# A change to a kernel

A Trainium2 kernel in raw Bass. Each change is traced through the code before it is run; then its result is given, and at the end why.

## The inputs

From the reference program:

~~~python
kernel_name = 'mk_flamingo_gated_d2_seqx_r4_3dc5e5'
~~~

The reference program's inputs, by name, type and shape:

~~~text
x: float32 [8, 256, 512]
ctx_2048: float32 [8, 256, 512]
_lenS2: int32 [8]
g_xattn: float32 [2]
g_ffn: float32 [2]
L0_ffn_gate_w: float32 [512, 32]
L0_ffn_w_gate: float32 [32, 512, 192]
L0_ffn_w_up: float32 [32, 512, 192]
L0_ffn_w_down: float32 [32, 192, 512]
L1_xattn_w_q: float32 [512, 512]
L1_xattn_b_q: float32 [512]
L1_xattn_w_k: float32 [512, 512]
L1_xattn_b_k: float32 [512]
L1_xattn_w_v: float32 [512, 512]
L1_xattn_b_v: float32 [512]
L1_xattn_w_k_img: float32 [512, 512]
L1_xattn_b_k_img: float32 [512]
L1_xattn_w_v_img: float32 [512, 512]
L1_xattn_b_v_img: float32 [512]
L1_xattn_w_o: float32 [512, 512]
L1_xattn_b_o: float32 [512]
L1_xattn_g_q: float32 [512]
L1_xattn_g_k: float32 [512]
L1_xattn_g_k_img: float32 [512]
L1_ffn_weight: float32 [512, 512]
L1_ffn_bias: float32 [512]
~~~

## The kernel

This version passes the check below. Parts that the changes do not touch are left out, as marked.

~~~python
import numpy as np
from contextlib import ExitStack
import concourse.bass as bass
from concourse import mybir
F32 = mybir.dt.float32
F16 = mybir.dt.float16
BF16 = mybir.dt.bfloat16
I32 = mybir.dt.int32
ALU = mybir.AluOpType
ACT = mybir.ActivationFunctionType
AX = mybir.AxisListType.X
P = 128
B, S, H = 8, 256, 512
T = B * S
QT = S // P
HC = H // P
NH, D = 16, 32
E, FI, TOPK = 32, 192, 8
CAP = 2 * (T * TOPK // E)
TPE = CAP // P
BPE = T // P
NONE = E * BPE
MT = T * TOPK // P + E
ROW = H + E
GU = 2 * FI
WEXP = HC * GU + 2 * H
NR, NW, NY = 2, 4, 4
AHEAD = 4
SENT = 6
LAST_ADDS = 4
BY_ACT = (1, 3, 5)
CLEAR = 8
LN_EPS, RMS_EPS, TERN_EPS = 1e-5, 1e-6, 1e-10
MASKED = -1e30
SC_N = 2.0**10
SC_C = 2.0**8
SC_W = 2.0**8
SC_Q, SC_K = 2.0**4, 2.0**11
SC_H = 2.0**6
SC_A = 2.0**8
ROUND = 1.5 * 2.0**23
ORDER = (2, 3, 0, 1)
STEPS = QT * NH // 2
class Chain:
    def __init__(self, eng, sem, per_batch):
        self.eng, self.sem, self.per = eng, sem, per_batch
        self.base, self.n = 0, 0
    def batch(self, b):
        self.base, self.n = b * self.per, 0
    def mark(self, ins):
        ins.then_inc(self.sem, 1)
        self.n += 1
    def settle(self):
        self.eng.wait_ge(self.sem, self.base + self.n)
    def link(self, ins):
        self.mark(ins)
        self.settle()
    def end(self, name):
        assert self.n == self.per, (name, self.n, self.per)
def broadcast_rows(ap, n):
    return bass.AP(ap.tensor, ap.offset, [[0, n], [1, ap.shape[-1]]])
def rep(ap, n, at):
    dims = [list(d) for d in ap.ap]
    dims.insert(at, [0, n])
    return bass.AP(ap.tensor, ap.offset, dims)
def keep_warm(nc, bank, id16, n):
    for _ in range(n):
        nc.tensor.matmul(bank[:, :], id16[:], rep(id16[:], 4, 1), start=True, stop=True)
class Batch:
    def __init__(self, n, par, half):
        self.n, self.par, self.half = n, par, half
    def next(self):
        return Batch(self.n + 1, 1 - self.par, self.half + self.par)
    def prev(self):
        return Batch(self.n - 1, 1 - self.par, self.half - (1 - self.par))
def over_batches(first, body, last):
    first(Batch(0, 0, 0))
    for n in range(1, B - 1):
        body(Batch(n, n % 2, n // 2))
    last(Batch(B - 1, 1, (B - 1) // 2))
ORDER_PREP0 = ["ln", "c", "S0", "S1", "xn", "S2", "S3", "q", "S4", "S5", "S6", "S7"]
ORDER_POST0 = ["o0", "m0", "o1", "m1", "pw", "n0", "x0", "n1", "x1", "y0", "y1", "z0", "z1", "g", "ra", "rb", "ex"]
ORDER_POST0 += ["rc", "pos", "rd", "re", "rf", "rg"]
# ... lines 84 to 105 left out
        9: ["<P4", "<S2"], 10: ["S3", "P5"], 12: ["S4", "S5"], 13: ["S6", "S7"], 15: ["v"]},
    act={0: ["sc"], 1: ["T0"], 2: ["T1"], 4: ["sx"], 5: ["P0"], 6: ["P1", "T2"], 7: ["k0", "T3"], 8: ["k1", "P3"],
         9: ["P4"], 10: ["k2"], 11: ["k3"]},
    pool={5: ["xc"], 7: ["P1"], 11: ["P4"]},
    dve={0: ["sc"], 2: ["P0"], 4: ["xc", "P1", "xn"], 6: ["sx", "P2"], 7: ["k0", "P3"], 8: ["k1", "S0", "S1"],
         9: ["P4", "S2"], 10: ["S3", "r", "k2"], 11: ["P5"], 12: ["k3", "S4", "S5"], 13: ["S6", "S7"]})
POST1 = dict(
    pe={0: ["a0"], 1: ["a1"], 5: ["<c0", "c1"], 6: ["d0"], 8: ["d1"], 13: ["<g0", "g1"], 14: ["<h0"], 15: ["h1"]},
    act={1: ["b0"], 4: ["b1", "c0"], 5: ["c1"], 11: ["f0"], 13: ["f1", "g0", "g1"]},
    pool={10: ["d1"]},
    dve={0: ["a0"], 1: ["a1"], 3: ["b0"], 5: ["b1"], 7: ["d0"], 9: ["d1"], 11: ["e"], 12: ["f0"], 13: ["f1"],
         14: ["h0"], 15: ["h1"]})
POST_LAST1 = dict(
    pe={0: ["a0"], 1: ["a1"], 3: ["<c0", "c1"], 4: ["d0"], 5: ["d1"], 8: ["<g0", "g1"], 9: ["<h0", "h1"]},
    act={1: ["b0"], 2: ["b1"], 3: ["c0", "c1"], 7: ["f0", "f1"], 8: ["g0", "g1"]},
    pool={5: ["d1"]},
    dve={0: ["a0"], 1: ["a1"], 2: ["b0", "b1"], 4: ["d0"], 5: ["d1"], 6: ["e"], 7: ["f0", "f1"], 9: ["h0"], 10: ["h1"]})
FIRST_HALF = dict(
    pe={9: ["a0"], 12: ["<c0"], 13: ["<d0"]},
    act={11: ["b0"], 12: ["c0"]},
    pool={14: ["d0"]},
    dve={10: ["a0"], 11: ["b0"], 14: ["d0"]})
SECOND_HALF = dict(pe=["a1", "g0", "c1", "h0", "d1", "g1", "h1"], act=["f0", "b1", "g0", "c1", "f1", "g1"], pool=["d1"],
                   dve=["e0", "a1", "f0", "b1", "h0", "d1", "e1", "f1", "h1"])
IDLE_IN, IDLE_BEHIND = {4: 5}, {3: 5, 4: 2, 9: 5, 10: 2}
TABLES = dict(PREP0=PREP0, POST0=POST0, PREP1=PREP1, POST1=POST1)
def pieces(table, s):
    return [piece.lstrip("<") for piece in table.get(s, [])]
def in_order(table, order):
    found = [piece for s in table for piece in pieces(table, s)]
    return [piece for piece in order if piece in found]
def side_work(prep, post, do_prep, do_post):
    def side(s, early):
        todo = [(do_prep, piece) for piece in prep.get(s, [])]
        todo[1:1] = [(do_post, piece) for piece in post.get(s, [])]
        for do, piece in todo:
            if piece.startswith("<") == early:
                do(piece.lstrip("<"))
    return side
class Attention:
    def __init__(self, nc, sb, sem, bank, tag, causal, scale, v, id32, id16, idb, maskb):
        self.nc, self.causal, self.scale, self.v = nc, causal, scale, v
        self.id32, self.id16, self.idb, self.maskb = id32, id16, idb, maskb
        self.pS, self.pT, self.pO = bank[0:2], (bank[2:4] if causal else (bank[2],)), bank[4]
        self.banks = (bank[5], bank[7 if causal else 3])
        self.parts = sb(tag + "parts", [P, 2 * QT, NH, 4, D], F16)
        self.stack = sb(tag + "stack", [P, 2, 2, NH, S], F16)
        self.nmax = sb(tag + "nmax", [P, 4, 2])
        self.bias = sb(tag + "bias", [P, 4, 2])
        self.probs = sb(tag + "probs", [P, 2, 2, S])
        self.probsT = sb(tag + "probsT", [P, 2, 4 * P])
        self.sums = sb(tag + "sums", [P, 2, QT, NH])
        self.outT = sb(tag + "outT", [P, 2, QT, H])
        self.hi_ready, self.parts_ready = sem(tag + "hi_ready"), sem(tag + "parts_ready")
        self.stack_ps, self.stack_ready, self.stack_by_act = sem(tag + "stack_ps"), sem(tag + "stack_ready"), sem(tag + "stack_by_act")
        self.scores_made, self.max_made, self.bias_made = sem(tag + "scores"), sem(tag + "max"), sem(tag + "bias_s")
        self.probs_made, self.turned, self.probsT_made = sem(tag + "probs_s"), sem(tag + "turned"), sem(tag + "probsT_s")
        self.out_made, self.out_read = sem(tag + "out_made"), sem(tag + "out_read")
    def copied(self, n, k):
        if not self.causal:
            return self.stack_ready, 8 * n + k + 2
        if k in BY_ACT:
            return self.stack_by_act, len(BY_ACT) * n + BY_ACT.index(k) + 1
        rest = [i for i in range(8) if i not in BY_ACT]
        return self.stack_ready, len(rest) * n + rest.index(k) + 2
    def wait_stack(self, eng, n):
        eng.wait_ge(*self.copied(n, 5))
        eng.wait_ge(*self.copied(n, 7))
    def nk_of(self, s):
        return P if self.causal and s < STEPS // 2 else S
    def pe_scores(self, b, s):
        qt, nk = s // (STEPS // 2), self.nk_of(s)
        for u in range(2):
            h = 2 * (s % (STEPS // 2)) + u
            o = self.pS[s % 2][:, u * S : u * S + nk]
            last = self.nc.tensor.matmul(o, self.stack[:, b.par, 0, h, qt * P : (qt + 1) * P],
                                    self.stack[:, b.par, 1, h, 0:nk], start=True, stop=not self.causal)
            if self.causal:
                last = self.nc.tensor.matmul(self.pS[s % 2][:, u * S + qt * P : u * S + (qt + 1) * P], self.idb[:], self.maskb[:],
                                        start=False, stop=True)
        last.then_inc(self.scores_made, 1)
    def pe_pv(self, pe, b, s):
        qt, j = s // (STEPS // 2), s % (STEPS // 2)
        nkt = self.nk_of(s) // P
        pe.wait_ge(self.probsT_made, STEPS * b.n + s + 1)
        if j == 0:
            pe.wait_ge(self.out_read, 2 * b.n + qt + 1)
        for u in range(2):
            h = 2 * j + u
            r, g = h % 4, h // 4
            for kt in range(nkt):
                last = self.nc.tensor.matmul(self.pO[D * r : D * r + D, g * P : (g + 1) * P], self.v[:, b.par, kt, D * h : D * h + D],
                                        self.probsT[:, s % 2, (2 * kt + u) * P : (2 * kt + u + 1) * P],
                                        start=kt == 0, stop=kt == nkt - 1)
        if j == STEPS // 2 - 1:
            last.then_inc(self.out_made, 1)
    def pe_step(self, pe, b, s, more, before=True, between=None):
        nkt = self.nk_of(s) // P
        pe.wait_ge(self.probs_made, STEPS * b.n + s + 1)
        if s + 2 < STEPS:
            self.pe_scores(b, s + 2)
        elif more:
            if s + 2 == STEPS:
                self.wait_stack(pe, b.next().n)
            self.pe_scores(b.next(), s + 2 - STEPS)
        if len(self.pT) == 1 and not (isinstance(b.n, int) and b.n == 0 and s == 0):
            pe.wait_ge(self.probsT_made, STEPS * b.n + s)
        for kt in range(nkt):
            for u in range(2):
                last = self.nc.tensor.transpose(self.pT[s % len(self.pT)][:, (2 * kt + u) * P : (2 * kt + u + 1) * P],
                                           self.probs[:, s % 2, u, kt * P : (kt + 1) * P], self.id32[:])
        last.then_inc(self.turned, 1)
        if between:
            between()
        if s > 0:
            self.pe_pv(pe, b, s - 1)
        elif before:
            self.pe_pv(pe, b.prev(), STEPS - 1)
    def act_exp(self, act, b, s):
        qt, nk = s // (STEPS // 2), self.nk_of(s)
        act.wait_ge(self.bias_made, STEPS * b.n + s + 1)
        for u in range(2):
            h = 2 * (s % (STEPS // 2)) + u
            last = self.nc.scalar.activation(self.probs[:, s % 2, u, 0:nk], self.pS[s % 2][:, u * S : u * S + nk], ACT.Exp,
                                        bias=self.bias[:, s % 4, u : u + 1], scale=self.scale,
                                        accum_out=self.sums[:, b.par, qt, h : h + 1])
        last.then_inc(self.probs_made, 1)
    def act_step(self, act, b, s, more):
        if s + 1 < STEPS:
            self.act_exp(act, b, s + 1)
        elif more:
            self.act_exp(act, b.next(), 0)
        w = self.nk_of(s) // P * 2 * P
        act.wait_ge(self.turned, STEPS * b.n + s + 1)
        self.nc.scalar.activation(self.probsT[:, s % 2, 0:w], self.pT[s % len(self.pT)][:, 0:w], ACT.Copy).then_inc(self.probsT_made, 1)
        if self.causal and s == STEPS // 2:
            self.act_out(act, b, 0)
        if self.causal and s == 0 and b.n > 0:
            self.act_out(act, b.prev(), 1)
    def act_out(self, act, b, t):
        act.wait_ge(self.out_made, 2 * b.n + t + 1)
        self.nc.scalar.activation(self.outT[:, b.par, t, :], self.pO[:, :], ACT.Copy).then_inc(self.out_read, 1)
    def act_stack(self, act, b, k):
        j = ORDER[k // 2]
        act.wait_ge(self.stack_ps, 8 * b.n + k + 9)
        self.nc.scalar.activation(self.stack[:, b.par, j // QT, 8 * (k % 2) : 8 * (k % 2) + 8, (j % QT) * P : (j % QT + 1) * P],
                                  self.banks[k % len(self.banks)][:, :].bitcast(F16).rearrange("p (h q) -> p h q", h=8), ACT.Copy).then_inc(self.stack_by_act, 1)
    def dve_max(self, dve, b, s):
        nk = self.nk_of(s)
        dve.wait_ge(self.scores_made, STEPS * b.n + s + 1)
        v = self.pS[s % 2][:, :].rearrange("p (u k) -> p u k", u=2)[:, :, 0:nk]
        self.nc.vector.tensor_reduce(self.nmax[:, s % 4, :], v, AX, ALU.max).then_inc(self.max_made, 1)
        dve.wait_ge(self.max_made, STEPS * b.n + s + 1)
        self.nc.vector.tensor_scalar(self.bias[:, s % 4, :], self.nmax[:, s % 4, :], -self.scale, None, ALU.mult).then_inc(self.bias_made, 1)
    def dve_step(self, dve, b, s, more, before=True):
        if s + 2 < STEPS:
            self.dve_max(dve, b, s + 2)
        elif more:
            self.dve_max(dve, b.next(), s + 2 - STEPS)
        if s == STEPS // 2 and not self.causal:
            self.dve_out(dve, b, 0)
        if s == 0 and before and not self.causal:
            self.dve_out(dve, b.prev(), 1)
    def dve_out(self, dve, b, t):
        dve.wait_ge(self.out_made, 2 * b.n + t + 1)
        self.nc.vector.tensor_copy(self.outT[:, b.par, t, :], self.pO[:, :]).then_inc(self.out_read, 1)
    def part(self, j, which):
        return self.parts[:, j, :, which * (2 if j < QT else 1), :]
    def act_hi(self, act, b, i, src, scale):
        act.wait_ge(self.stack_ps, 8 * b.n + 2 * i + 2)
        self.nc.scalar.activation(self.part(ORDER[i], 0), src.rearrange("p (h d) -> p h d", d=D), ACT.Copy, scale=scale)\
          .then_inc(self.hi_ready, 1)
    def dve_lo(self, dve, b, i, src, scale, chain):
        j = ORDER[i]
        dve.wait_ge(self.hi_ready, 4 * b.n + i + 1)
        chain.link(self.nc.vector.scalar_tensor_tensor(self.part(j, 1), src.rearrange("p (h d) -> p h d", d=D), scale,
                                                       self.part(j, 0), ALU.mult, ALU.subtract))
        if j < QT:
            dup, of = self.parts[:, j, :, 1:4:2, :], self.parts[:, j, :, 0:4:2, :]
        else:
            dup, of = self.parts[:, j, :, 2:4, :], self.parts[:, j, :, 0:2, :]
        self.nc.vector.tensor_copy(dup, of).then_inc(self.parts_ready, 1)
    def pe_stack(self, pe, b, k):
        j = ORDER[k // 2]
        pe.wait_ge(self.parts_ready, 4 * b.n + k // 2 + 1)
        n, before = b.n - (k < 2), (k - 2) % 8
        if n >= 0:
            pe.wait_ge(*self.copied(n, before))
        o = self.banks[k % len(self.banks)][:, :].bitcast(F16)
        for u in range(8):
            last = self.nc.tensor.transpose(o[:, u * P : (u + 1) * P],
                                            self.parts[:, j, 8 * (k % 2) + u, :, :].rearrange("p a d -> p (a d)"), self.id16[:])
        last.then_inc(self.stack_ps, 1)
    def dve_stack(self, dve, b, k):
        j = ORDER[k // 2]
        dve.wait_ge(self.stack_ps, 8 * b.n + k + 9)
        self.nc.vector.tensor_copy(self.stack[:, b.par, j // QT, 8 * (k % 2) : 8 * (k % 2) + 8, (j % QT) * P : (j % QT + 1) * P],
                                   self.banks[k % len(self.banks)][:, :].bitcast(F16).rearrange("p (h q) -> p h q", h=8)).then_inc(self.stack_ready, 1)
class Shared:
    def __init__(self, nc, es):
        def sb(name, shape, dt=F32):
            return es.enter_context(nc.sbuf_tensor(name, shape, dt))
        def dram(name, shape, dt=F32):
            return nc.dram_tensor(name, shape, dt, kind="Internal").ap()
# ... lines 310 to 326 left out
        self.bank = [es.enter_context(nc.psum_tensor(f"bank{i}", [P, 512], F32)) for i in range(8)]
# ... lines 328 to 334 left out
        self.vecs_in, self.ctx_in = es.enter_context(nc.semaphore("vecs_in")), es.enter_context(nc.semaphore("ctx_in"))
        self.y_added = [es.enter_context(nc.semaphore(f"y_added{t}")) for t in range(QT)]
        self.y_out = [es.enter_context(nc.semaphore(f"y_out{i}")) for i in range(NY)]
        self.odd_added = [es.enter_context(nc.semaphore(f"odd_added{t}")) for t in range(QT)]
    def gather(self, nc, to, n, t, k, add):
        ix = bass.IndirectOffsetOnAxis(ap=self.slot_ix[:, QT * n + t, k : k + 1], axis=0)
        if add:
            return nc.gpsimd.indirect_dma_start(to, None, self.y_tiles[0 : (MT + 1 - k) * P, :], ix, compute_op=ALU.add)
        return nc.gpsimd.indirect_dma_start(to, None, self.y_tiles[0 : (MT + 1 - k) * P, :], ix)
# ... lines 344 to 356 left out
    def add_rows(self, nc, pool, n, i):
        turn, t = divmod(i, QT)
        done = TOPK * n + turn - TOPK // 2
        pool.wait_ge(self.y_added[t], 16 * done)
        self.gather(nc, self.xs[:, QT * n + t, :], n, t, TOPK - 1 - turn, True).then_inc(self.y_added[t], 16)
class Plan:
    def __init__(self, nc, es):
        def sb(name, shape, dt=F32):
            return es.enter_context(nc.sbuf_tensor(name, shape, dt))
        def sem(name):
            return es.enter_context(nc.semaphore(name))
# ... lines 368 to 391 left out
    def send_last(self, nc, shared, i):
        k, t = TOPK - 1 - i // QT, i % QT
        nc.gpsimd.indirect_dma_start(shared.x_slots, bass.IndirectOffsetOnAxis(ap=shared.slot_ix[:, QT * (B - 1) + t, k : k + 1], axis=0),
                                     shared.xe[:, (B - 1) % 2, t, :], None,
                                     bounds_check=NONE * P - 1, oob_is_err=False).then_inc(self.last_sent[k], 16)
    def clear(self, sp, shared, e):
        row = sp.value_load(self.t_free[0:1, e : e + 1], min_val=0, max_val=NONE * P)
        sp.dma_start(shared.x_slots[bass.ds(row, P), :], shared.blank[:, :]).then_inc(self.cleared[e // 4], 16)
def layer0(nc, shared, plan, proj, x, ctx, g_xattn, g_ffn, gate_w, w_experts, mats, ternary):
    es = ExitStack()
    with es:
        def sb(name, shape, dt=F32):
            return es.enter_context(nc.sbuf_tensor(name, shape, dt))
        def sem(name):
            return es.enter_context(nc.semaphore(name))
        def sems(name, n):
            return [sem(f"{name}{i}") for i in range(n)]
# ... lines 409 to 455 left out
        N_CONST, FIRST_SEND = 21, 10
        stage = at.parts[:, :, :, :, :].rearrange("p j h a d -> p (j h a d)").bitcast(F32)[:, 0 : HC * H]
        bX, bGU, bHT = bank[0:2], bank[2:4], bank[4:6]
        TAB_FREE, TAB_X, TAB_DVE, TAB_MOVE = 1, 19, 29, 33
        PREP, POST = TABLES["PREP0"], TABLES["POST0"]
        READ, COPIED = ["o0", "o1", "g", "pos"], ["x0", "x1"]
        M_POST = 6
        def pe_prep0(pe, b, piece):
            at.pe_stack(pe, b, int(piece[1]))
        def act_prep0(act, b, piece):
            if piece == "q":
                for t in range(QT):
                    act.wait_ge(xn_ready, QT * b.n + t + 1)
                    at.act_hi(act, b, QT + t, xn[:, t, :], SC_N)
            if piece[0] == "S":
                at.act_stack(act, b, int(piece[1]))
            if piece == "c":
                act.wait_ge(c_loaded[b.par], 16 * b.half + 16)
                for t in range(QT):
                    at.act_hi(act, b, t, cbuf[:, b.par, t, :], SC_C)
        def pool_prep0(pool, b, piece):
            if piece == "ln":
                pool.wait_ge(x_var, b.n + 1)
                nc.gpsimd.tensor_tensor(rstd[:, 0, :], mv[:, 0, :, 1], neghalf[:, 0:QT], ALU.pow).then_inc(x_rstd, 1)
# ... lines 480 to 537 left out
        def part_of(b, t, k):
            return xe[:, b.par, t, 0:H].bitcast(F16)[:, k * H : (k + 1) * H]
        def act_post0(act, b, piece):
# ... lines 541 to 543 left out
            elif piece[0] == "y":
                t = int(piece[1])
                act.wait_ge(xe_norm, QT * b.n + t + 1)
                if t == 0 and b.n >= 2:
                    act.wait_ge(xe_sent[b.par], 16 * QT * TOPK * b.half)
                nc.scalar.activation(part_of(b, t, 0), xen[:, t, :], ACT.Copy, scale=SC_N).then_inc(xe_hi, 1)
            else:
                t = int(piece[1])
                act.wait_ge(post_ps, M_POST * b.n + 3 + t)
                nc.scalar.activation(xeT[:, t, :], mPost[:, :], ACT.Copy).then_inc(post_copied, 1)
        def pool_post0(pool, b, piece):
            pool.wait_ge(p_var, b.n + 1)
            nc.gpsimd.tensor_tensor(rstd[:, 1, :], mv[:, 1, :, 1], neghalf[:, 0:QT], ALU.pow).then_inc(p_rstd, 1)
        def pool_send(pool, b, k):
            if k == 0:
                pool.wait_ge(xe_lo, QT * b.n + QT)
                pool.wait_ge(xe_full, b.n + 1)
                pool.wait_ge(slots_ready, b.n + 1)
                pool.sem_inc(pool_post, 1)
            t = k // TOPK
            nc.gpsimd.indirect_dma_start(shared.x_slots, bass.IndirectOffsetOnAxis(ap=slot_ix[:, QT * b.n + t, k % TOPK : k % TOPK + 1], axis=0),
                                         xe[:, b.par, t, :], None,
                                         bounds_check=NONE * P - 1, oob_is_err=False).then_inc(xe_sent[b.par], 16)
        K_POST0 = 22
        def dve_post0(dve, b, piece, chain):
            def mine(t):
                return xs[:, bass.ds(QT * b.n + t, 1), :].rearrange("p a h -> p (a h)") if not isinstance(b.n, int) else xs[:, QT * b.n + t, :]
            t = int(piece[1]) if piece[1:].isdigit() else 0
            if piece[0] == "o":
# ... lines 573 to 595 left out
            elif piece == "ra":
# ... lines 597 to 600 left out
                for t in range(QT):
                    chain.mark(nc.vector.max(top[:, t, :], lg[:, t, :]))
            elif piece == "rb":
                chain.settle()
# ... lines 605 to 617 left out
            elif piece == "rd":
                dve.wait_ge(gate_exp, b.n + 1)
                chain.link(nc.vector.tensor_tensor(ex[:, :, :], ex[:, :, :], chosen[:, :, :], ALU.mult))
                chain.link(nc.vector.tensor_reduce(ws[:, :], ex[:, :, :], AX, ALU.add))
                chain.link(nc.vector.tensor_scalar(ws[:, :], ws[:, :], SC_H * SC_W, None, ALU.mult))
                chain.mark(nc.vector.reciprocal(ws[:, :], ws[:, :]))
# ... lines 624 to 633 left out
            elif piece == "rg":
                chain.settle()
                dve.sem_inc(dve_held, 1)
                for t in range(QT):
                    chain.mark(nc.vector.max(k8[:, t, :], key[:, t, :]))
                chain.settle()
                nc.vector.tensor_scalar(slot_ix[:, QT * b.n : QT * b.n + QT, :], k8[:, :, :], -1.0, None, ALU.add).then_inc(slots_ready, 1)
                chain.end("post0")
        @block.sync
        def _(sp):
# ... lines 644 to 648 left out
            def load(b):
                bi = b.n if isinstance(b.n, int) else bass.ds(b.n, 1)
                src = (lambda v: v[b.n]) if isinstance(b.n, int) else (lambda v: v[bass.ds(b.n, 1)].rearrange("a p t h -> p (a t) h"))
                sp.dma_start(xs[:, bass.ds(QT * b.n, QT), :], src(xv)).then_inc(x_loaded[b.par], 16)
                sp.dma_start(cbuf[:, b.par, :, :], src(cv)).then_inc(c_loaded[b.par], 16)
            def body(b):
                sp.wait_ge(at.out_made, 2 * b.prev().n + 2)
                load(b.next())
# ... lines 657 to 661 left out
            def weights_of(b):
                if b.n in (2, 3):
                    sp.dma_start(plan.raw[:, b.n - 2, :], w_experts[b.n - 2]).then_inc(plan.first_in[b.n - 2], 16)
# ... lines 665 to 675 left out
            def const(ins):
                ins.then_inc(consts, 1)
                n[0] += 1
                pool.wait_ge(consts, n[0])
            def select(m, op, fill, base, step, mult):
                const(g.affine_select(out=m, in_=m, compare_op=op, fill=fill, base=base, pattern=[[step, m.shape[-1]]],
                                      channel_multiplier=mult))
# ... lines 683 to 706 left out
            def send_next():
                n, k = divmod(sends[0], SENDS)
                pool_send(pool, Batch(n, n % 2, n // 2), k)
                sends[0] += 1
            def body(b, prep, post):
                for s in range(STEPS):
                    for piece in pieces(POST["pool"], s) if post else []:
                        pool_post0(pool, b.prev(), piece)
                    for piece in pieces(PREP["pool"], s) if prep else []:
                        pool_prep0(pool, b.next(), piece)
                    ready = SENDS * (b.n - 1 + (s >= FIRST_SEND))
                    if sends[0] < ready:
                        pool.wait_ge(at.probs_made, STEPS * b.n + s + 1)
                        send_next()
# ... lines 721 to 744 left out
        def _(act):
# ... lines 746 to 752 left out
            def body(b, prep, post, more):
                for s in range(STEPS):
                    at.act_step(act, b, s, more)
                    for piece in pieces(POST["act"], s) if post else []:
                        act_post0(act, b.prev(), piece)
                    for piece in pieces(PREP["act"], s) if prep else []:
                        act_prep0(act, b.next(), piece)
# ... lines 760 to 765 left out
            for c in range(HC):
                nc.scalar.activation(proj.ternary[:, c * H : (c + 1) * H], stage[:, c * H : (c + 1) * H], ACT.Abs,
                                     accum_out=plan.absum[:, c : c + 1]).then_inc(plan.abs_made, 1)
        def tables(dve):
            v, chain = nc.vector, Chain(dve, plan.tab, 0)
            dve.wait_ge(plan.tab_ps, 1)
            row_e, row_f, row_w, row_n, row_a, row_b, row_c = plan.rows
            row_u, row_x = row_c, row_f
            chain.mark(v.scalar_tensor_tensor(plan.t_free[:, :], bHT[1][0:1, 0:E], float(CAP), shared.first_free[:, :], ALU.min, ALU.add))
            chain.link(v.tensor_copy(plan.counts[:, :], bX[0][0:E, 0:1]))
            chain.link(v.tensor_scalar(plan.over[:, :], shared.thr[:, :], plan.counts[:, 0:1], None, ALU.is_lt))
            chain.link(v.tensor_reduce(plan.tiles[:, :], plan.over[:, :], AX, ALU.add))
            chain.mark(v.tensor_scalar(plan.tiles16[:, :], plan.tiles[:, :], 1.0, None, ALU.add))
            assert chain.n == 5
# ... lines 780 to 819 left out
        def _(dve):
# ... lines 821 to 833 left out
            def body(b, do_prep, do_post, more):
                for s in range(STEPS):
                    at.dve_step(dve, b, s, more, before=do_post)
                    for piece in pieces(POST["dve"], s) if do_post else []:
                        dve_post0(dve, b.prev(), piece, post)
                    for piece in pieces(PREP["dve"], s) if do_prep else []:
                        dve_prep0(dve, b.next(), piece, prep)
# ... lines 841 to 843 left out
            def ternary_scale():
                v, c, sc = nc.vector, Chain(dve, plan.tern, 0), proj.scale
                dve.wait_ge(plan.abs_ps, 1)
                c.link(v.tensor_reduce(sc[:, 0:1], bank[7][:, 0:HC], AX, ALU.add))
                c.link(v.tensor_scalar(sc[:, 0:1], sc[:, 0:1], 1.0 / (H * H), None, ALU.mult))
                c.mark(v.tensor_scalar(sc[:, 3:4], sc[:, 0:1], 1.0 / SC_N, None, ALU.mult))
                c.link(v.tensor_scalar(sc[:, 1:2], sc[:, 0:1], TERN_EPS, None, ALU.add))
                c.link(v.reciprocal(sc[:, 2:3], sc[:, 1:2]))
# ... lines 852 to 866 left out
            def body(b, prep, post, more):
                side = side_work(PREP["pe"] if prep else {}, POST["pe"] if post else {},
                                 lambda piece: pe_prep0(pe, b.next(), piece), lambda piece: pe_post0(pe, b.prev(), piece))
                for s in range(STEPS):
                    at.pe_step(pe, b, s, more, before=post, between=lambda: side(s, True))
                    idle = at.pT[(s + 1) % 2]
                    keep_warm(nc, idle, id16, IDLE_IN.get(s, 0) if post else 0)
                    side(s, False)
                    keep_warm(nc, idle, id16, IDLE_BEHIND.get(s, 0) if post else 0)
# ... lines 876 to 899 left out
class Projections:
    def __init__(self, nc, es):
        def sb(name, shape, dt=F32):
            return es.enter_context(nc.sbuf_tensor(name, shape, dt))
        self.w_hi = sb("w_hi", [P, 4, HC * H], F16)
        self.w_lo = sb("w_lo", [P, 4, HC * H], F16)
        self.ternary = sb("ternary", [P, HC * H], F16)
        self.scale = sb("scale", [P, 4])
class Tile:
    def __init__(self, n, place, oct):
        self.n, self.place, self.oct = n, place, oct
    def at(self, d):
        q, place = divmod(self.place + d, 8)
        return Tile(self.n + d, place, self.oct + q)
    def exists(self):
        return not isinstance(self.n, int) or 0 <= self.n < MT
    def column(self):
        return slice(self.n, self.n + 1) if isinstance(self.n, int) else bass.ds(self.n, 1)
def over_tiles(eng, step, turn=8, first=5, last=3):
    for t in range(first):
        step(Tile(t, t % 8, t // 8))
    with eng.Fori(0, (MT - last - first) // turn) as i:
        for k in range(turn):
            q, place = divmod(first + k, 8)
            step(Tile(turn * i + first + k, place, i + q))
    for t in range(MT - last, MT):
        step(Tile(t, t % 8, t // 8))
def experts(nc, shared, plan, proj, w_experts, mats, ternary, ctx, vecs):
    es = ExitStack()
    with es:
        def sb(name, shape, dt=F32):
            return es.enter_context(nc.sbuf_tensor(name, shape, dt))
        def sem(name):
            return es.enter_context(nc.semaphore(name))
        def sems(name, n):
            return [sem(f"{name}{i}") for i in range(n)]
# ... lines 936 to 958 left out
        def _(sp):
            x_blocks = shared.x_slots.rearrange("(n p) h -> n p h", p=P)
            y_blocks = shared.y_tiles[P : (MT + 1) * P, :].rearrange("(n p) h -> n p h", p=P)
            def load(t):
                block = sp.value_load(t_x[0:1, t.column()], min_val=0, max_val=NONE)
                sp.dma_start(xg[:, t.place, :], x_blocks[bass.ds(block, 1)].rearrange("a p h -> p (a h)")).then_inc(x_in[t.place], 16)
            def store(t):
                sp.wait_ge(y_ready, t.n + 1)
                sp.dma_start(y_blocks[bass.ds(t.n, 1)].rearrange("a p h -> p (a h)"), ysb[:, t.place % NY, :]).then_inc(y_out[t.place % NY], 16)
            def first_rows(t):
                sp.wait_ge(plan.last_sent[TOPK - 1 - t], 16 * QT)
# ... lines 970 to 975 left out
            def step(t):
                if t.at(-4).exists():
                    store(t.at(-4))
                if t.at(AHEAD).exists():
                    if isinstance(t.n, int) and t.n + AHEAD < E and (t.n + AHEAD) % 4 == 0:
                        sp.wait_ge(cleared[(t.n + AHEAD) // 4], 64)
                    if isinstance(t.n, int) and t.n + AHEAD < TOPK:
                        first_rows(t.n + AHEAD)
                    load(t.at(AHEAD))
                if isinstance(t.n, int) and t.n + CLEAR < E:
                    plan.clear(sp, shared, t.n + CLEAR)
                if isinstance(t.n, int) and 0 <= t.n - (E - 8) < 7:
                    k = t.n - (E - 8)
                    sp.dma_start(shared.vec[:, k, :], broadcast_rows(vecs[k], P)).then_inc(shared.vecs_in, 16)
                if isinstance(t.n, int) and t.n == E:
                    sp.dma_start(shared.cbuf1[:, :, :], ctx.rearrange("b (t p) h -> b p t h", p=P)[0]).then_inc(shared.ctx_in, 16)
            over_tiles(sp, step, first=E + AHEAD, last=AHEAD)
# ... lines 993 to 995 left out
        def _(pool):
            def load(e):
                if e >= NR:
                    pool.wait_ge(weights_ready, e - NR + 1)
                pool.dma_start(raw[:, e % NR, :], w_experts[e]).then_inc(w_in[e % NR], 16)
            def landed(e):
                if e < NR:
                    pool.wait_ge(plan.first_in[e], 16)
                else:
                    pool.wait_ge(w_in[e % NR], 16 * (e // NR))
                pool.sem_inc(raw_ready, 1)
            def load_matrix(m):
                if m < 4:
                    pool.dma_start(stage[:, :], mats[m].rearrange("p c h -> p (c h)")).then_inc(stage_in, 16)
                else:
                    pool.dma_start(stage[:, :].rearrange("p (c h) -> p c h", c=HC), ternary.rearrange("(c p) h -> p c h", p=P)).then_inc(stage_in, 16)
# ... lines 1012 to 1020 left out
            def step_of(ins):
                ins.then_inc(moving, 1)
                steps[0] += 1
                pool.wait_ge(moving, steps[0])
            def move(e):
                step_of(nc.gpsimd.tensor_scalar(slot_f[:, 1, :], slots, float((e + 1) * BPE * P), moved[:, e : e + 1], ALU.is_ge, ALU.mult))
                step_of(nc.gpsimd.tensor_tensor(slot_f[:, 0, :], slot_f[:, 0, :], slot_f[:, 1, :], ALU.add))
            def keep():
                f, g, mask = (slot_f[:, i, :] for i in range(3))
                step_of(nc.gpsimd.tensor_copy(f, slots))
                step_of(nc.gpsimd.tensor_scalar(g, f, 0.5 - CAP, 1.0 / (BPE * P), ALU.add, ALU.mult))
                step_of(nc.gpsimd.tensor_scalar(mask, g, ROUND, None, ALU.add))
                step_of(nc.gpsimd.tensor_scalar(mask, mask, -ROUND, None, ALU.add))
                step_of(nc.gpsimd.tensor_tensor(g, g, mask, ALU.subtract))
                step_of(nc.gpsimd.tensor_scalar(mask, g, 0.0, 1.0, ALU.is_lt, ALU.mult))
            def place():
                step_of(nc.gpsimd.tensor_scalar(slot_f[:, 0, :], slot_f[:, 0, :], float(P), None, ALU.add))
                step_of(nc.gpsimd.tensor_tensor(slot_f[:, 0, :], slot_f[:, 0, :], slot_f[:, 2, :], ALU.mult))
                step_of(nc.gpsimd.tensor_copy(slots, slot_f[:, 0, :]))
            def part(i):
# ... lines 1041 to 1048 left out
                else:
                    step_of(nc.gpsimd.tensor_scalar(q, q, proj.scale[:, 2:3], ROUND, ALU.mult, ALU.add))
                    step_of(nc.gpsimd.tensor_scalar(q, q, -ROUND, 1.0, ALU.add, ALU.min))
                    step_of(nc.gpsimd.tensor_scalar(proj.ternary[:, at], q, -1.0, None, ALU.max))
                if c == HC - 1 and m < 4:
                    load_matrix(m + 1)
            keep()
# ... lines 1056 to 1070 left out
        def _(pe):
            id32, id16 = shared.id32, shared.id16
            pe.sem_inc(y_ps, 1)
            def turn(t):
                pe.wait_ge(x_in[t.place], 16 * t.oct + 16)
                if t.at(-2).exists():
                    pe.wait_ge(x_ready, t.n - 1)
                rows, o = xg[:, t.place, 0:H].bitcast(F16), bX[t.place % 2][:, :].bitcast(F16)
                for c in range(2 * HC):
                    last = nc.tensor.transpose(o[:, c * P : (c + 1) * P], rows[:, c * P : (c + 1) * P], id16[:])
                last.then_inc(x_ps, 1)
            def gate_up(t, e):
# ... lines 1083 to 1088 left out
                for c in range(HC):
                    for k, (xo, wp) in enumerate(passes):
                        last = nc.tensor.matmul(bGU[t.place % 2][:, 0:GU], xT[:, t.place % 2, xo + c * P : xo + (c + 1) * P],
                                                wp[:, bass.ds(w, 1), c * GU : (c + 1) * GU].rearrange("p a w -> p (a w)"),
                                                start=c == 0 and k == 0, stop=c == HC - 1 and k == 2)
                last.then_inc(gu_ps, 1)
            def turn_h(t):
                pe.wait_ge(h_ready, t.n + 1)
                if t.at(-2).exists():
                    pe.wait_ge(ht_ready, t.n - 1)
                o = bHT[t.place % 2][:, :].bitcast(F16)
                for c in range(3):
                    last = nc.tensor.transpose(o[:, c * P : (c + 1) * P], hp[:, t.place % 2, c * P : (c + 1) * P], id16[:])
                last.then_inc(ht_ps, 1)
# ... lines 1103 to 1116 left out
            def step(t):
                code = pe.value_load(t_pe[0:1, t.column()])
                e, before = code & (E - 1), code >> 5
                if t.at(1).exists():
                    turn(t.at(1))
                gate_up(t, e)
                if t.at(-2).exists():
                    turn_h(t.at(-2))
                if t.at(-3).exists():
                    down(t.at(-3), before)
# ... lines 1127 to 1135 left out
        def _(act):
            def copy_x(t):
                act.wait_ge(x_ps, t.n + 1)
                if t.at(-2).exists():
                    act.wait_ge(gu_ps, t.n - 1)
                nc.scalar.activation(xT[:, t.place % 2, :], bX[t.place % 2][:, :].bitcast(F16), ACT.Copy).then_inc(x_ready, 1)
            def silu_of(t):
                act.wait_ge(gu_ps, t.n + 1)
                if t.at(-2).exists():
                    act.wait_ge(h_made, t.n - 1)
                nc.scalar.activation(sg[:, t.place % 2, :], bGU[t.place % 2][:, 0:FI], ACT.Silu, scale=1.0 / (SC_N * SC_W))\
                  .then_inc(silu, 1)
            def copy_h(t):
                act.wait_ge(ht_ps, t.n + 1)
                if t.at(-2).exists():
                    act.wait_ge(y_ps, t.n)
                nc.scalar.activation(hT[:, t.place % 2, :], bHT[t.place % 2][:, :].bitcast(F16)[:, 0 : 3 * P], ACT.Copy)\
                  .then_inc(ht_ready, 1)
            def weigh(t):
                e = act.value_load(t_e[0:1, t.column()]) & (E - 1)
                act.wait_ge(y_ps, t.n + 2)
                if t.at(-NY).exists():
                    act.wait_ge(y_out[t.place % NY], 16 * (2 * t.oct + t.place // NY))
                nc.scalar.activation(ysb[:, t.place % NY, :], bY[t.place % 2][:, :], ACT.Copy,
                                     scale=xg[:, t.place, bass.ds(e + H, 1)]).then_inc(y_ready, 1)
            nc.scalar.preload_act_table(ACT.Silu)
            copy_x(Tile(0, 0, 0))
            def step(t):
                if t.at(1).exists():
                    copy_x(t.at(1))
                silu_of(t)
                if t.at(-2).exists():
                    copy_h(t.at(-2))
                if t.at(-3).exists():
                    weigh(t.at(-3))
# ... lines 1171 to 1178 left out
        def _(dve):
            v = nc.vector
            def hidden(t):
                dve.wait_ge(silu, t.n + 1)
                if t.exists() and t.at(-1).exists():
                    dve.wait_ge(h_ready, t.n)
                v.scalar_tensor_tensor(hv[:, :], bGU[t.place % 2][:, FI:GU], SC_H / (SC_N * SC_W), sg[:, t.place % 2, :],
# ... lines 1186 to 1195 left out
            LATE = 3 * WEXP // 10
            def split(e, freed, early, late):
                w = e & (NW - 1)
                pick = lambda m, a, b: m[:, bass.ds(e & (NR - 1) if m is raw else w, 1), a:b].rearrange("p a w -> p (a w)")
                if early:
                    if freed is not None:
                        dve.wait_ge(y_ps, freed + 1)
                    dve.wait_ge(raw_ready, e + 1)
# ... lines 1204 to 1216 left out
            def step(t):
                code = dve.value_load(t_dve[0:1, t.column()])
                with dve.If((code & 1) > 0):
                    split((code >> 2) & (E - 1), None, False, True)
                hidden(t)
                with dve.If((code & 2) > 0):
                    split((code >> 7) & (E - 1), (code >> 12) & 255, True, False)
            over_tiles(dve, step, turn=4)
def layer1(nc, shared, weights, ctx, out):
    es = ExitStack()
    with es:
        def sb(name, shape, dt=F32):
            return es.enter_context(nc.sbuf_tensor(name, shape, dt))
        def sem(name):
            return es.enter_context(nc.semaphore(name))
# ... lines 1232 to 1236 left out
        B_O, B_T, G_Q, G_K = 3, 4, 5, 6
# ... lines 1238 to 1268 left out
        PREP, POST = TABLES["PREP1"], TABLES["POST1"]
        def post_of(b):
            return POST_LAST1 if b.n == B - 1 else POST
        K_Q_V = [(0, 0, 2), (0, 1, 3), (1, 2, 0), (1, 3, 1), (2, 0, 0), (2, 1, 1)]
        K_V_Q = [(0, 0, 2), (0, 1, 3), (2, 0, 0), (1, 2, 0), (1, 3, 1), (2, 1, 1)]
        def products_of(b):
            return K_Q_V if b.n == 0 else K_V_Q
        def squared_of(b):
            return [k for k, (m, _, _) in enumerate(products_of(b)) if m < 2]
        BOTH = ["a0", "a1", "c0", "c1", "d0", "d1", "g0", "g1", "h0", "h1"]
        HALVES = ["a0", "c0", "d0", "a1", "g0", "c1", "h0", "d1", "g1", "h1"]
        COPIES, SPLITS = "cg", "bf"
        def uses_of(b):
            return HALVES if b.n == B - 1 else BOTH
        def copied_of(b):
            return [u for u in uses_of(b) if u[0] in COPIES]
        def read_of(b):
            return [u for u in uses_of(b) if u[0] not in COPIES]
        def bank_of(b, t):
            return bProj if b.n == B - 1 and t == 0 else bPost
        def nth_split(b, piece):
            t, second = int(piece[1]), SPLITS.index(piece[0])
            return 4 * b.n + (2 * t + second if b.n == B - 1 else t + 2 * second) + 1
        def mine(b, t):
            if isinstance(b.n, int):
                return xs[:, QT * b.n + t, :]
            return xs[:, bass.ds(QT * b.n + t, 1), :].rearrange("p a h -> p (a h)")
        def products(o, xT, m):
            passes = [(0, w_hi[:, m, :]), (0, w_lo[:, m, :]), (H, w_hi[:, m, :])] if m < 4 else \
                     [(0, weights.ternary[:, :]), (H, weights.ternary[:, :])]
            todo = [(c, xo, w) for c in range(HC) for xo, w in passes]
            for n, (c, xo, w) in enumerate(todo):
                last = nc.tensor.matmul(o, xT[:, xo + c * P : xo + (c + 1) * P], w[:, c * H : (c + 1) * H],
                                        start=n == 0, stop=n == len(todo) - 1)
            return last
        def turn16(o, src):
            for k in range(2 * HC):
                last = nc.tensor.transpose(o[:, :].bitcast(F16)[:, k * P : (k + 1) * P], src[:, k // HC, (k % HC) * P : (k % HC + 1) * P],
                                           shared.id16[:])
            return last
        def pe_prep(pe, b, piece):
# ... lines 1310 to 1317 left out
            elif piece[0] == "P":
                m, j, _ = products_of(b)[k]
                pe.wait_ge(t_read, 4 * b.n + j + 1)
                if not (isinstance(b.n, int) and 6 * b.n + k == 0):
                    pe.wait_ge(pj_read, 6 * b.n + k)
                products(bProj[:, :], halfT[:, j, :], m).then_inc(pj_ps, 1)
# ... lines 1324 to 1329 left out
        def source(k):
            return cbuf[:, k, :] if k < QT else xn[:, k - QT, :]
        def act_prep(act, b, piece):
            k = int(piece[1]) if piece[1:].isdigit() else 0
            if piece == "sx":
                act.wait_ge(xn_ready, b.n + 1)
                for t in range(QT, 2 * QT):
                    nc.scalar.activation(halves[:, t, 0, :], source(t), ACT.Copy, scale=SC_N).then_inc(half_hi, 1)
            elif piece == "sc":
                act.wait_ge(at.stack_ps, 8 * b.n + 8)
                act.wait_ge(ctx_in, 16 * b.n + 16)
                for t in range(QT):
                    nc.scalar.activation(halves[:, t, 0, :], source(t), ACT.Copy, scale=SC_C).then_inc(half_hi, 1)
            elif piece[0] == "T":
                act.wait_ge(t_ps, 4 * b.n + k + 1)
                if k == 0 and not (isinstance(b.n, int) and b.n == 0):
                    act.wait_ge(pj_ps, 6 * b.n)
                nc.scalar.activation(halfT[:, k, :], at.banks[k % 2][:, :].bitcast(F16), ACT.Copy).then_inc(t_read, 1)
            elif piece[0] == "P":
                j, n = products_of(b)[k][2], 4 * b.n + squared_of(b).index(k)
                act.wait_ge(pj_read, 6 * b.n + k + 1)
                if not (isinstance(n, int) and n == 0):
                    act.wait_ge(sq_made, n)
                nc.scalar.activation(junk[:, :], proj[:, j, :], ACT.Square, accum_out=ss[:, j : j + 1]).then_inc(sq_made, 1)
            elif piece[0] == "k":
                j = ORDER[k]
# ... lines 1356 to 1362 left out
        ROWS = QT * TOPK
# ... lines 1364 to 1377 left out
        K_PREP = 2 * QT + 2 * QT
        def dve_prep_(dve, b, piece, chain):
# ... lines 1380 to 1396 left out
            elif piece in ("sx", "sc"):
                if piece == "sc" and b.n > 0:
                    chain.batch(b.n)
                for j in range(QT) if piece == "sc" else range(QT, 2 * QT):
# ... lines 1401 to 1422 left out
        def pe_post(pe, b, piece):
# ... lines 1424 to 1430 left out
            else:
                before = uses[k - 1] if k else "h1"
            if k == 0 and bank is bProj:
                pe.wait_ge(pj_read, 6 * B)
            elif before[0] in COPIES:
# ... lines 1436 to 1449 left out
        def act_post(act, b, piece):
            t = int(piece[1]) if piece[1:] else 0
            if piece[0] in "bf":
                act.wait_ge(a_ready, nth_split(b, piece))
                nc.scalar.activation(a16[:, t, 0, :], att[:, t, :], ACT.Copy, scale=SC_A if piece[0] == "b" else SC_N).then_inc(a_hi, 1)
            elif piece[0] in COPIES:
                act.wait_ge(po_ps, 10 * b.n + uses_of(b).index(piece) + 1)
                nc.scalar.activation(aT[:, t, :], bank_of(b, t)[:, :].bitcast(F16), ACT.Copy).then_inc(po_copied, 1)
        def pool_post(pool, b, piece):
            t = int(piece[1])
            which = slice(t, t + 1) if b.n == B - 1 else slice(0, QT)
            pool.wait_ge(p_var, b.n + 1 + (t if b.n == B - 1 else 0))
            nc.gpsimd.tensor_tensor(rstd[:, 1, which], mv[:, 1, which, 1], shared.neghalf[:, which], ALU.pow).then_inc(p_rstd, 1)
        K_POST = 1 + 3 * QT
        def dve_post_(dve, b, piece, chain):
# ... lines 1465 to 1467 left out
            if piece[0] == "a":
                if t == 0:
                    chain.batch(b.n)
                if last or t == 0:
                    which = slice(t, t + 1) if last else slice(0, QT)
                    dve.wait_ge(at.probs_made, STEPS * b.n + (STEPS // QT * (t + 1) if last else STEPS))
# ... lines 1474 to 1501 left out
            elif piece[0] == "h":
                dve.wait_ge(po_ps, 10 * b.n + uses.index(piece) + 1)
                dve.wait_ge(out_free, 2 * b.n + 1)
                v.scalar_tensor_tensor(outb[:, t, :], bank_of(b, t)[:, :], weights.scale[:, 3:4], vec[:, B_T, :], ALU.mult, ALU.add).then_inc(po_read, 1)
                dve.wait_ge(po_read, 6 * b.n + read_of(b).index(piece) + 2)
                v.scalar_tensor_tensor(outb[:, t, :], outb[:, t, :], gates[:, 3:4], mine(b, t), ALU.mult, ALU.add).then_inc(out_ready, 1)
                if t == QT - 1 and not last:
                    chain.end("post1")
        @block.sync
        def _(sp):
            cv = ctx.rearrange("b (t p) h -> b p t h", p=P)
            ov = out.rearrange("b (t p) h -> b p t h", p=P)
            at_batch = lambda v, b: v[b.n] if isinstance(b.n, int) else v[bass.ds(b.n, 1)].rearrange("a p t h -> p (a t) h")
            def load(b):
                sp.dma_start(cbuf[:, :, :], at_batch(cv, b)).then_inc(ctx_in, 16)
            def store(b):
                sp.wait_ge(out_ready, 2 * b.n + 2)
                sp.dma_start(at_batch(ov, b), outb[:, :, :]).then_inc(out_stored, 16)
                sp.wait_ge(out_stored, 16 * b.n + 16)
                sp.sem_inc(out_free, 2)
            def load_next(b):
                sp.wait_ge(at.parts_ready, 4 * b.n + 4)
                load(b.next())
# ... lines 1525 to 1550 left out
            def add_next(n):
                for _ in range(n):
                    shared.add_rows(nc, pool, *divmod(added[0], ROWS))
                    added[0] += 1
# ... lines 1555 to 1559 left out
            def body(b, prep, post):
                for s in range(STEPS):
                    for piece in pieces(post_of(b)["pool"], s) if post else []:
                        pool_post(pool, b.prev(), piece)
                    for piece in pieces(FIRST_HALF["pool"], s) if b.n == B - 1 else []:
                        pool_post(pool, b, piece)
                    for piece in pieces(PREP["pool"], s) if prep else []:
                        pool_prep(pool, b.next(), piece)
                    if b.n + 2 < B:
                        pool.wait_ge(at.probs_made, STEPS * b.n + s + 1)
                        add_next(1)
# ... lines 1571 to 1580 left out
            def body(b, prep, post, more):
                for s in range(STEPS):
                    at.act_step(act, b, s, more)
                    for piece in pieces(post_of(b)["act"], s) if post else []:
                        act_post(act, b.prev(), piece)
                    for piece in pieces(FIRST_HALF["act"], s) if b.n == B - 1 else []:
                        act_post(act, b, piece)
                    for piece in pieces(PREP["act"], s) if prep else []:
                        act_prep(act, b.next(), piece)
# ... lines 1590 to 1617 left out
            def body(b, do_prep, do_post, more):
                for s in range(STEPS):
                    at.dve_step(dve, b, s, more, before=do_post)
                    for piece in pieces(post_of(b)["dve"], s) if do_post else []:
                        dve_post_(dve, b.prev(), piece, post)
                    for piece in pieces(FIRST_HALF["dve"], s) if b.n == B - 1 else []:
                        dve_post_(dve, b, piece, post)
                    for piece in pieces(PREP["dve"], s) if do_prep else []:
                        dve_prep_(dve, b.next(), piece, prep)
# ... lines 1627 to 1646 left out
            def body(b, prep, post, more):
                side = side_work(PREP["pe"] if prep else {}, post_of(b)["pe"] if post else {},
                                 lambda piece: pe_prep(pe, b.next(), piece), lambda piece: pe_post(pe, b.prev(), piece))
                for s in range(STEPS):
                    at.pe_step(pe, b, s, more, before=post, between=lambda: side(s, True))
                    side(s, False)
                    for piece in pieces(FIRST_HALF["pe"], s) if b.n == B - 1 else []:
                        pe_post(pe, b, piece)
# ... lines 1655 to 1662 left out
def flamingo(nc, x, ctx, g_xattn, g_ffn, gate_w, w_experts, mats, vecs, ternary, out):
    with ExitStack() as es:
        shared = Shared(nc, es)
        weights = Projections(nc, es)
        with ExitStack() as es_plan:
            plan = Plan(nc, es_plan)
            layer0(nc, shared, plan, weights, x, ctx, g_xattn, g_ffn, gate_w, w_experts, mats, ternary)
            experts(nc, shared, plan, weights, w_experts, mats, ternary, ctx, vecs)
        layer1(nc, shared, weights, ctx, out)
# ... lines 1672 to 1686 left out
def kernel(**inputs):
# ... lines 1688 to 1693 left out
    for name, a in arrange(inputs).items():
        arrays[f"in_{name}_dram"] = _np.ascontiguousarray(a)
        args.append(nc.dram_tensor(f"in_{name}_dram", a.shape, _mybir.dt.from_np(a.dtype), kind="ExternalInput").ap())
    args.append(nc.dram_tensor("out_0_dram", (B, S, H), F32, kind="ExternalOutput").ap())
# ... lines 1698 to 1701 left out
~~~

## The check

Each version is built for the chip and then run in the instruction-level simulator with its race detector on. The run must end, and the outputs must be finite and agree with the reference within bounds. A version can fail by a data race, a semaphore race, a deadlock, NaN or inf, wrong values, a read of memory that it has not written, or a refusal by the build. The simulator fills memory that was never written with NaN and refuses most reads of bytes that still belong to an earlier tile.

## Change 1, to the kernel above

~~~diff
--- before.py
+++ after.py
@@ -33,6 +33,7 @@
 LN_EPS, RMS_EPS, TERN_EPS = 1e-5, 1e-6, 1e-10
 MASKED = -1e30
 SC_N = 2.0**10
+HUGE = 3.0e38
 SC_C = 2.0**8
 SC_W = 2.0**8
 SC_Q, SC_K = 2.0**4, 2.0**11
@@ -150,7 +151,7 @@
         self.banks = (bank[5], bank[7 if causal else 3])
         self.parts = sb(tag + "parts", [P, 2 * QT, NH, 4, D], F16)
         self.stack = sb(tag + "stack", [P, 2, 2, NH, S], F16)
-        self.nmax = sb(tag + "nmax", [P, 4, 2])
+        self.scaled = sb(tag + "scaled", [P, 2, S])
         self.bias = sb(tag + "bias", [P, 4, 2])
         self.probs = sb(tag + "probs", [P, 2, 2, S])
         self.probsT = sb(tag + "probsT", [P, 2, 4 * P])
@@ -158,7 +159,7 @@
         self.outT = sb(tag + "outT", [P, 2, QT, H])
         self.hi_ready, self.parts_ready = sem(tag + "hi_ready"), sem(tag + "parts_ready")
         self.stack_ps, self.stack_ready, self.stack_by_act = sem(tag + "stack_ps"), sem(tag + "stack_ready"), sem(tag + "stack_by_act")
-        self.scores_made, self.max_made, self.bias_made = sem(tag + "scores"), sem(tag + "max"), sem(tag + "bias_s")
+        self.scores_made, self.bias_made = sem(tag + "scores"), sem(tag + "bias_s")
         self.probs_made, self.turned, self.probsT_made = sem(tag + "probs_s"), sem(tag + "turned"), sem(tag + "probsT_s")
         self.out_made, self.out_read = sem(tag + "out_made"), sem(tag + "out_read")
     def copied(self, n, k):
@@ -253,10 +254,10 @@
     def dve_max(self, dve, b, s):
         nk = self.nk_of(s)
         dve.wait_ge(self.scores_made, STEPS * b.n + s + 1)
-        v = self.pS[s % 2][:, :].rearrange("p (u k) -> p u k", u=2)[:, :, 0:nk]
-        self.nc.vector.tensor_reduce(self.nmax[:, s % 4, :], v, AX, ALU.max).then_inc(self.max_made, 1)
-        dve.wait_ge(self.max_made, STEPS * b.n + s + 1)
-        self.nc.vector.tensor_scalar(self.bias[:, s % 4, :], self.nmax[:, s % 4, :], -self.scale, None, ALU.mult).then_inc(self.bias_made, 1)
+        for u in range(2):
+            last = self.nc.vector.tensor_scalar(self.scaled[:, u, 0:nk], self.pS[s % 2][:, u * S : u * S + nk], -self.scale, HUGE,
+                                                ALU.mult, ALU.min, accum_out=self.bias[:, s % 4, u : u + 1])
+        last.then_inc(self.bias_made, 1)
     def dve_step(self, dve, b, s, more, before=True):
         if s + 2 < STEPS:
             self.dve_max(dve, b, s + 2)
~~~

### Trace

1. The diff, hunk by hunk.
   - Constants: adds `HUGE = 3.0e38`.
   - `Attention.__init__`: removes `nmax` ([P,4,2] fp32, 32 bytes per partition). Adds `scaled` ([P,2,S] fp32, 2*256*4 = 2048 bytes per partition), with no dimension indexed by the step.
   - Semaphores: removes `max_made`; `scores_made` and `bias_made` stay.
   - `dve_max`: removes the `tensor_reduce` into `nmax`, the wait on `max_made`, and the small `tensor_scalar` into `bias`. Adds two `tensor_scalar` instructions, u = 0 and 1. They read `pS[s % 2][:, u*S : u*S+nk]`, write `scaled[:, u, 0:nk]`, and give an accumulator output to `bias[:, s % 4, u:u+1]`. The second raises `bias_made`.

2. Names and counts. Does anything printed still use `nmax` or `max_made`? Their printed uses were all in `__init__` and `dve_max`, and both places are changed. `bias_made` still rises by one per step, to 16*b.n+s+1 (STEPS = 2*16//2 = 16), which matches `act.wait_ge(self.bias_made, STEPS * b.n + s + 1)` in `act_exp`. The count is sound, so no deadlock comes from it.

3. Space. Growth is 2048 - 32 = 2016 bytes per partition per `Attention`. The other allocations of each layer are partly left out (`__init__` among them), so no total can be formed. Nothing printed shows an overflow.

4. Arithmetic. Does the new bias equal -scale * max? The elementwise result is -scale*x for any finite score. If the accumulator folds with the second operation, `ALU.min`, the output is min(-scale*x) = -scale*max(x) for positive scale, the old value. The choice of HUGE as neutral operand fits that reading. Masked entries start as about -1e30 and become about +1e30*scale, far below 3e38 and finite, so they never win the minimum while an unmasked key exists. The fold rule of this instruction is not stated in the Trainium skill, so some doubt remains, but no printed line contradicts it.

5. Operand legality. The source is PSUM fp32, one tensor input, read by Vector. The outputs are fp32 in SBUF. Columns u*256 to u*256+nk with nk 128 or 256 stay inside the 512-column bank. The Trainium skill's PSUM page speaks of `tensor_scalar` with an accumulator output as an existing form. Nothing here asks for a refusal.

6. Reads of unwritten memory. `scaled` is never read. Both columns of `bias[:, s % 4]` are written, u = 0 and u = 1, before `bias_made` rises on the second. Does an increment on u = 1 cover u = 0? `act_exp` uses the same form on Scalar, and the Trainium skill describes the Vector queue as strict FIFO with a pipeline drain after each operation. The ACT read of column 0 is therefore taken as covered.

7. PSUM access. `dve_max(s)` waits for `scores_made >= 16n+s+1`, and ACT reads the same bank only after `bias_made` for s. The next PE write of `pS[s % 2]` is `pe_scores(s+2)`, after `probs_made >= 16n+s+1`. That follows ACT's exp of s, which follows both Vector reads. The bank is ordered.

8. Reuse of `bias`. Slot s % 4 is rewritten at s+4. `dve_max(s+4)` waits for scores s+4, which PE made after `probs_made` of s+2, after exp of s. That reuse is safe.

9. Reuse of `scaled`. `dve_max(s)` and `dve_max(s+1)` both write `scaled[:, 0, 0:nk]` and `scaled[:, 1, 0:nk]`. Which wait proves the writes of s finished before those of s+1 begin? The only wait in `dve_max(s+1)` is `scores_made >= 16n+s+2`. Scores s+1 come from `pe_step(s-1)`, which first waits for `probs_made >= 16n+s`. That value means exp(s-1) is done, hence `bias_made` for s-1. It says nothing about s.

10. By hand, batch 0, at a stretch where Vector has no side work between two steps. `POST1["dve"]` has no key 2, the printed PREP tail beside it has keys 0, 2, 4, 6 and so on with no key 3, and in the first batch `prep` may run without `post`. With step 3 free of pieces:
   - `dve_step(3)` issues `dve_max(5)`: wait `scores_made >= 6`, write `scaled[0]`, `scaled[1]`, raise `bias_made` to 6.
   - `dve_step(4)` issues `dve_max(6)`: wait `scores_made >= 7`, write `scaled[0]`, `scaled[1]`.
   - Scores 6 come from `pe_step(4)` after `probs_made >= 5`, meaning exp(4), meaning `bias_made >= 5`, which is `dve_max(4)`.
   - `dve_max(5)` raises `bias_made` to 6, and nothing before `dve_max(6)` waits for 6.
   The first instruction of step 6 thus overwrites bytes of step 5's first instruction with only Vector program order between them. The second pair is nearer still: `scaled[1]` of 5 is the last Vector work before step 6 starts.
   The first trips agree: step 0 and step 1 scores are the initial pair, neither depending on `bias_made`.

11. Does Vector queue order count as ordering for two writes? The kernel's own habits bear on this. In `act_prep`, the Square pieces write `junk[:, :]`, which no printed line reads. Yet each waits with `act.wait_ge(sq_made, n)` for the preceding Square. Its other operands need no such wait: `proj[:, j]` is covered by `pj_read`, and `ss` columns differ. The wait's visible purpose is write after write on one engine. In `hidden`, Vector waits on `h_ready, t.n` before rewriting its scratch `hv`. Pool waits on `moving` after each `step_of`. The programming model says same-engine waits are often required because pipelines are deep. The Trainium skill's Vector engine page says the gap after each operation is a start-to-start gap and no data-visibility fence, though what it measured stale was reads after writes. The unguarded `scaled` reuse is therefore a pair that a race detector of this kind would report.

12. The removed wait. `dve.wait_ge(self.max_made, 16n+s+1)` came inside every `dve_max`, after all earlier Vector work was issued, and so also settled that work. With it, write order across neighbouring steps would have been mostly established; without it no printed line in `dve_step` settles anything. Side pieces use their own chains, with `dve_post0`, `dve_prep0`, `dve_post_` and `dve_prep_` partly left out. Whether one leaned on the removed wait cannot be read from the printed lines.

13. Weighing. Counts, banks, `bias` slots and value range close. What is open is `scaled`, a single buffer rewritten each step, with the wait chain reaching only step s-1. This arises on every run, first at steps 0 and 1 of layer 0, before any output could be compared. The doubt on the other side is that two writes in order on one queue with no reader may be accepted as ordered. A different fold rule for the accumulator would give a wrong bias, but is less likely. The forecast is a data race on `scaled`.

Verdict before the run: it fails with a data race (chance of passing: 35 in 100).

### Result

The version failed with a data race.

~~~text
RaceCondition: Single-core race (core 0)
WRITE(l0_scaled) without proper synchronization with prior op WRITE(l0_scaled) which is DVE instruction #22, but this WRITE is only synchronized with DVE instructions through #21.
Prior Instruction I-1738 : DVE TensorScalarPtr wait:S[l0_scores]>=1 out=[dt.float32@l0_scaled_set:[[512, 128], [1, 128]], dt.float32@l0_bias_set:[[8, 128], [1, 1]]] in=[dt.float32@bank0_set:[[512, 128], [1, 128]], -0.0000006743495761743046, 300000000000000000000000000000000000000] op0=AluOpType.mult reverse0=False op1=AluOpType.min reverse1=False apply_transpose=False is_tensor_scalar_addr=False is_scalar_tensor_tensor=False is_tensor_tensor_scan=False negate_second_output=False 
Current Instruction I-1741 : DVE TensorScalarPtr wait:S[l0_scores]>=2 out=[dt.float32@l0_scaled_set:[[512, 128], [1, 128]], dt.float32@l0_bias_set+2:[[8, 128], [1, 1]]] in=[dt.float32@bank1_set:[[512, 128], [1, 128]], -0.0000006743495761743046, 300000000000000000000000000000000000000] op0=AluOpType.mult reverse0=False op1=AluOpType.min reverse1=False apply_transpose=False is_tensor_scalar_addr=False is_scalar_tensor_tensor=False is_tensor_tensor_scan=False negate_second_output=False 
~~~

## Trying a fix

Step 9 found it: `scaled` is rewritten with no wait reaching the previous step. I-1738 (#22, `bank0`, `scores` 1) is step 0's u = 0 write. I-1741 (`bank1`, `scores` 2) is step 1's, synchronized only through #21. Waiting for the step's own `bias_made` also restores the settling noted in step 12.

~~~diff
--- before.py
+++ after.py
@@ -259,4 +259,5 @@
                                                 ALU.mult, ALU.min, accum_out=self.bias[:, s % 4, u : u + 1])
         last.then_inc(self.bias_made, 1)
+        dve.wait_ge(self.bias_made, STEPS * b.n + s + 1)
     def dve_step(self, dve, b, s, more, before=True):
         if s + 2 < STEPS:
~~~

The added wait sees both writes of `scaled` finished before Vector issues anything later. Its count, 16n + s + 1, is reached by the instruction just issued, so it needs no other engine and adds no deadlock. It settles at least what the removed `max_made` wait settled, including side pieces. No space is added. The remaining risk is the fold rule of the accumulator output: a sum instead of a minimum would now show as wrong values. Chance of passing: 82 in 100.

The patched version passed the check.

The passing run confirms that waiting for the step's own `bias_made` cures the fault for the check; the patched version was not run on a chip. It orders somewhat more than `scaled` needs: a wait just before the next step's first write would also separate the steps, and would leave side pieces issued between the two steps unordered by it. `ALU.min` and the accumulator output stay, and the run showed no wrong values.

## Why change 1 failed

The rule comes from the message: a second write to the same bytes must be synchronized with the first when both are on Vector (DVE). Before the change, `nmax` had a slot per s % 4, and the wait on `max_made` inside each `dve_max` settled the reduction and all Vector work before it.

No printed line reads `scaled`. The `bias` columns that ACT reads have their own slot s % 4 and `bias_made`. Late or mixed bytes in `scaled` would change no result, so this is a checker objection.

On a chip. Only the checker objects to this; by the code and the pages no harm to the result on a chip follows (not run).

The trace in hindsight. Step 9 decided it, and step 13 named the reported pair, steps 0 and 1 of layer 0.

Step 10 is false in "The second pair is nearer still". The order is u0, u1, u0, u1, so each pair has exactly one instruction between its writes.

Step 12 is false in "no printed line in `dve_step` settles anything". The `scores_made` wait inside `dve_max(s)` settles Vector work through the `dve_max` of step s-2 once the first two steps are past, as step 9's own chain shows.

Step 10's remark on the first trips rested on initial calls that are left out; the message agrees with it. Step 4's fold doubt closes in the simulator, since the patched version keeps the same `ALU.min` accumulator and passes. Step 3's space doubt closes in the build, with `scaled` at its size unchanged. Step 12's doubt about side pieces is not answered: the patched version's wait settles at least as much earlier Vector work as the removed one did, so the run cannot show whether a piece leaned on it.

To carry over. When a change adds a throwaway output buffer to an instruction repeated on Vector, find the wait or explicit drain that proves the previous write to those bytes finished, starting with the first two trips. This checker wants it on Vector even if nothing reads the buffer.
